# A change to a kernel

A Trainium2 kernel in raw Bass. Each change is traced through the code before it is run; then its result is given, and at the end why.

## The inputs

From the reference program:

~~~python
kernel_name = 'mk_metaformer_d2_conv_nhwc256_r4_7118b2'
~~~

The reference program's inputs, by name, type and shape:

~~~text
x: float32 [8, 56, 56, 64]
L0_conv_qkv_w: float32 [192, 64]
L0_conv_qkv_b: float32 [192]
L0_conv_lepe_w: float32 [64, 1, 3, 3]
L0_conv_lepe_b: float32 [64]
L0_conv_out_w: float32 [64, 64]
L0_conv_out_b: float32 [64]
L0_ffn_router_w: float32 [8, 64]
L0_ffn_w1: float32 [8, 64, 64]
L0_ffn_b1: float32 [8, 64]
L0_ffn_w2: float32 [8, 64, 64]
L0_ffn_b2: float32 [8, 64]
L1_conv_kernel: float32 [3, 3, 64, 64]
L1_ffn_gate_w: float32 [64, 8]
L1_ffn_gate_b: float32 [8]
L1_ffn_W1: float32 [8, 64, 128]
L1_ffn_b1: float32 [8, 128]
L1_ffn_W2: float32 [8, 128, 64]
L1_ffn_b2: float32 [8, 64]
~~~

## The kernel

This version passes the check below. Parts that the changes do not touch are left out, as marked.

~~~python
import concourse.bass as bass
from concourse import mybir
from contextlib import ExitStack
F32 = mybir.dt.float32
U32 = mybir.dt.uint32
BF16 = mybir.dt.bfloat16
ALU = mybir.AluOpType
ACT = mybir.ActivationFunctionType
AX = mybir.AxisListType
B, H, W, C = 8, 56, 56, 64
NWIN = 7
REG = NWIN * NWIN
RH = H // NWIN
RTOK = RH * RH
NHEAD, HD, TOPK = 8, 8, 4
NKEY = TOPK * RTOK
KSEL = NKEY // 8
HP = NHEAD // 2
STRIP = RH * W
NSTRIP = B * NWIN
TILE, NT = 112, 4
NE = 8
PW = W + 2
NREG = B * REG
SLOTS = 2 * NWIN
TURNS = NSTRIP // 2
RING = 7
AHEAD = 5
GONE = -3.0e38
VH = 2 * HD
HQ = 4
GATHER = 16 * (2 * TOPK + 1)
def program(nc, x, out, w):
    ctx = ExitStack()
    with ctx:
        def sb(name, shape, dt=F32):
            return ctx.enter_context(nc.sbuf_tensor(name, shape, dt))
        def pb(name):
            return ctx.enter_context(nc.psum_tensor(name, [128, 512], F32))
        ahead = []
        def sem(name, start=0):
            s = ctx.enter_context(nc.semaphore(name))
            if start:
                ahead.append((s, start))
            return s
        def sems(name, n, start=0):
            return [sem(f"{name}{k}", start) for k in range(n)]
        def alone(eng):
            eng.sem_inc(passed[eng.engine], 1)
        def split(eng, n, by):
            return (n // by, n % by) if isinstance(n, int) else (eng.snap(n // by), eng.snap(n % by))
        def dram(name, shape, dt=F32):
            return nc.dram_tensor(name, shape, dt).ap()
# ... lines 54 to 69 left out
        zpadb = sb("zpadb", [C, B, PW], BF16)
        ident_b = sb("ident_b", [128, 128], BF16)
        sel_b = [sb(f"sel_b{n}", [128, g, 128], BF16) for n, g in ((0, NE // 2), (1, NE))]
        b2_b = [sb(f"b2_b{n}", [128, 3, C], BF16) for n in (0, 1)]
        b2_d = [sb(f"b2_d{n}", [128, C]) for n in (0, 1)]
# ... lines 75 to 131 left out
        s_ps = [pb("s_ps0"), pb("s_ps1")]
        pT_ps, o_ps, a_ps = pb("pT_ps"), pb("o_ps"), pb("a_ps")
        y_ps, h_ps, g_ps = pb("y_ps"), pb("h_ps"), pb("g_ps")
        passed = {e.engine: ctx.enter_context(nc.semaphore(f"passed_{n}")) for n, e in
# ... lines 136 to 159 left out
        b_pt = sem("b_pt")
        b_ptc = sem("b_ptc", 1)
        b_pv = sem("b_pv", RING)
        b_att = sem("b_att", 1)
# ... lines 164 to 178 left out
        def stats(dve, src, st, mv, chain, chained, then):
            for t in range(NT):
                dve.bn_stats(out=st[:, t, :], in_=src[:, t, :]).then_inc(chain, 1)
            for t in range(NT):
                dve.wait_ge(chain, chained + t + 1)
                alone(dve)
                last = dve.bn_aggr(out=mv[:, t, :], in_=st[:, t, :])
            last.then_inc(then, 1)
        def rstd(pool, mv, rs, eps, tmp, tmped, then):
            pool.tensor_scalar(out=rs[:, :], in0=mv[:, :, 1], scalar1=eps, scalar2=1.0,
                               op0=ALU.add, op1=ALU.mult).then_inc(tmp, 1)
            pool.wait_ge(tmp, tmped + 1)
            pool.tensor_tensor(out=rs[:, :], in0=rs[:, :], in1=k["mhalf"][0:TILE, 0:NT],
                               op=ALU.pow).then_inc(then, 1)
        def normalise(eng, src, mv, rs, dst, chain, count, then):
            wide = [TILE, NT, C]
            eng.tensor_tensor(out=dst[:, :, :], in0=src[:, :, :], in1=mv[:, :, 0:1].broadcast_to(wide),
                              op=ALU.subtract).then_inc(chain, 1)
            eng.wait_ge(chain, count)
            alone(eng)
            eng.tensor_tensor(out=dst[:, :, :], in0=dst[:, :, :], in1=rs[:, :].unsqueeze(2).broadcast_to(wide),
                              op=ALU.mult).then_inc(then, 1)
        def to_channels(pe, src, ps):
            for t in range(NT):
                last = pe.transpose(ps[0:C, t * TILE:(t + 1) * TILE], src[:, t, :], k["ident"][0:TILE, 0:TILE])
            return last
        def sp_a(sp, tau, i, step):
# ... lines 206 to 219 left out
                sp.dma_start(q_d[bass.ds(s * NWIN, NWIN)].rearrange("w c h t -> c w (h t)"),
                             a_qe[i][:].rearrange("c w h t -> c w (h t)")).then_inc(put, 16)
                sp.wait_ge(a_ev, 5 * s + 15)
                sp.dma_start(v_d[bass.ds(s * NWIN, NWIN)].rearrange("w t c -> t w c"), a_v[i][:]).then_inc(put, 16)
                sp.dma_start(vpad_d[bass.ds(b, 1), :, bass.ds(y * RH + 1, RH), :].rearrange("a c h w -> (a c) h w"),
                             a_vT[i][:]).then_inc(put, 16)
        def dve_a(dve, tau, i, step):
            s = tau * 2 + i
            if step == 1:
                dve.wait_ge(a_in[i], 16 * (tau + 1))
                dve.wait_ge(a_norm, s + 1)
                alone(dve)
                stats(dve, a_x[i], a_st[i], a_mv[i], a_bn, 4 * s, a_stat)
            if step == 5:
                dve.wait_ge(a_ev, 5 * s + 12)
                dve.wait_ge(a_out[i], 96 * tau + 80)
                dve.tensor_reduce(out=a_sum[i][:, :], in_=a_qk[i][:], op=ALU.add, axis=AX.X).then_inc(a_pool, 1)
        def pool_a(pool, tau, i, step):
            s = tau * 2 + i
            if step == 1:
                pool.wait_ge(a_stat, s + 1)
                alone(pool)
                rstd(pool, a_mv[i], a_rs[i], 1e-6, a_tmp, s, a_rstd)
                pool.wait_ge(a_rstd, s + 1)
                pool.wait_ge(a_ev, 5 * s + 1)
                alone(pool)
                normalise(pool, a_x[i], a_mv[i], a_rs[i], a_xn[i], a_sub, s + 1, a_norm)
        def pe_a(pe, tau, i, step):
            s = tau * 2 + i
            if step == 3:
                pe.wait_ge(a_norm, s + 3)
                alone(pe)
                to_channels(pe, a_xn[i], a_ps).then_inc(a_full, 1)
                pe.wait_ge(a_ev, 5 * s + 11)
                alone(pe)
                pe.matmul(a_ps[:, 0:STRIP], k["wqkv"][:, 0:128], a_xT[i][:, :], start=True, stop=True).then_inc(a_full, 1)
                pe.wait_ge(a_ev, 5 * s + 13)
                alone(pe)
            if step == 4:
                for n in range(NWIN):
                    last = pe.matmul(a_ps[0:RTOK, n * C:(n + 1) * C], a_xT[i][:, n * RTOK:(n + 1) * RTOK],
                                     k["wqkv"][:, 128:192], start=True, stop=True)
                last.then_inc(a_full, 1)
                pe.wait_ge(a_ev, 5 * s + 14)
                alone(pe)
                pe.matmul(a_ps[0:C, 0:STRIP], k["wqkv"][:, 128:192],
                          a_xT[i][:, :].rearrange("c (w h q) -> c h w q", w=NWIN, h=RH),
                          start=True, stop=True).then_inc(a_full, 1)
                pe.wait_ge(a_ev, 5 * s + 15)
                alone(pe)
        def act_a(act, tau, i, step):
            s = tau * 2 + i
            if step == 3:
                act.wait_ge(a_full, 4 * s + 1)
                act.activation(a_xT[i][0:C, :].rearrange("c (w h q) -> c h w q", w=NWIN, h=RH),
                               a_ps[0:C, 0:STRIP].rearrange("c (h w q) -> c h w q", h=RH, w=NWIN), ACT.Copy).then_inc(a_ev, 1)
                act.wait_ge(a_out[i], 96 * tau + 80)
                act.wait_ge(a_full, 4 * s + 2)
                act.wait_ge(a_pool, s + 1)
                act.activation(a_qk[i][:].rearrange("c w t -> c (w t)"), a_ps[:, 0:STRIP], ACT.Copy).then_inc(a_ev, 1)
                for h in range(HQ):
                    last = act.activation(a_qe[i][:, :, h, :], a_ps[0:C, 0:STRIP].rearrange("c (w t) -> c w t", w=NWIN),
                                          ACT.Copy, scale=k["head"][0:C, h:h + 1])
                last.then_inc(a_ev, 1)
            if step == 4:
                act.wait_ge(a_full, 4 * s + 3)
                act.activation(a_v[i][:].rearrange("t w c -> t (w c)"), a_ps[0:RTOK, 0:STRIP], ACT.Copy).then_inc(a_ev, 1)
                act.wait_ge(a_full, 4 * s + 4)
                act.activation(a_vT[i][:, :, 1:W + 1], a_ps[0:C, 0:STRIP].rearrange("c (h w) -> c h w", h=RH),
                               ACT.Copy).then_inc(a_ev, 1)
        def sp_t(sp, tau, i, step, full):
            s = tau * 2 + i
            if step == 0:
                b, _ = split(sp, s, NWIN)
                for j in range(2):
                    strips = TURNS if full else tau + (4, 3 + i)[j]
                    sp.wait_ge(a_out[j], 96 * strips + 80)
                    alone(sp)
                sp.wait_ge(t_ev, s + 1)
                sp.dma_start(t_q[i][:], qr_d[bass.ds(s, 1)].rearrange("a c w -> (a c) w")).then_inc(t_in[i], 16)
                sp.dma_start(t_k[i][:], kr_d[bass.ds(b, 1)].rearrange("a c w -> (a c) w")).then_inc(t_in[i], 16)
        def pe_t(pe, tau, i, step):
            s = tau * 2 + i
            if step == 1:
                pe.wait_ge(t_in[i], 32 * (tau + 1))
                alone(pe)
                pe.matmul(a_ps[0:NWIN, 0:REG], t_q[i][:, :], t_k[i][:, :], start=True, stop=True).then_inc(t_full, 1)
                pe.wait_ge(t_ev, s + 3)
                alone(pe)
        def act_t(act, tau, i, step):
            s = tau * 2 + i
            if step == 1:
                act.wait_ge(t_full, s + 1)
                act.wait_ge(t_idx, s + 1)
                act.activation(t_a[i][:, :], a_ps[0:NWIN, 0:REG], ACT.Copy).then_inc(t_ev, 1)
        def dve_t(dve, tau, i, step):
            s = tau * 2 + i
            if step == 2:
                dve.wait_ge(t_ev, s + 3)
                alone(dve)
                dve.max(out=t_v[i][:, :], in_=t_a[i][:, :]).then_inc(t_max, 1)
                dve.wait_ge(t_used, s + 1)
                dve.wait_ge(t_max, s + 1)
                alone(dve)
                dve.max_index(out=t_i[i][:, :], in_max=t_v[i][:, :], in_values=t_a[i][:, :]).then_inc(t_idx, 1)
        def sp_gather(sp, tau, r):
            reg, slot = tau * SLOTS + r, r % RING
            b, _ = split(sp, reg, REG)
            got, win = b_in[slot], r % NWIN
            if win == 0:
                sp.wait_ge(t_idx, tau * 2 + r // NWIN + 3)
                alone(sp)
            sp.wait_ge(b_pv, reg + 1)
            alone(sp)
            _, best = nc.values_load_multi_w_load_instructions(t_i[(r // NWIN) % 2][win:win + 1, 0:TOPK], engines=[sp.engine],
                                                               min_val=0, max_val=REG - 1)
            for j in range(TOPK):
                src = sp.snap(best[j] + b * REG)
                half = (j % 2) * RTOK
                sp.dma_start(b_k[slot][:, j, :], k_d[bass.ds(src, 1)].rearrange("a c t -> (a c) t")).then_inc(got, 16)
                sp.dma_start(b_v[slot][half:half + RTOK, j // 2, :], v_d[bass.ds(src, 1)].rearrange("a t c -> (a t) c")).then_inc(got, 16)
            sp.dma_start(b_q[slot][:].rearrange("c h t -> c (h t)"),
                         q_d[bass.ds(reg, 1)].rearrange("a c h t -> (a c) (h t)")).then_inc(got, 16)
            if win == NWIN - 1:
                sp.sem_inc(t_used, 1)
        def pe_scores(pe, tau, r):
            reg = tau * SLOTS + r
            pe.wait_ge(b_in[r % RING], GATHER * (tau * 2 + r // RING + 1))
            pe.wait_ge(b_sc, reg + 1)
            alone(pe)
            for t in range(2):
                for g in range(2):
                    part = slice(32 * g, 32 * g + 32)
                    last = pe.matmul(s_ps[g][:, t * NKEY:(t + 1) * NKEY],
                                     b_q[r % RING][part, 2 * t:2 * t + 2, :].rearrange("c h t -> c (h t)"),
                                     b_k[r % RING][part, :, :].rearrange("c j t -> c (j t)"), start=True, stop=True)
            last.then_inc(b_qk, 1)
        def act_scores(act, tau, r):
            reg = tau * SLOTS + r
            act.wait_ge(b_exp, reg + 1)
            act.wait_ge(b_qk, reg + 3)
            for g in range(2):
                last = act.activation(b_s[r % 2][:, 2 * g:2 * g + 2, :].rearrange("p t n -> p (t n)"), s_ps[g][:, :], ACT.Copy)
            last.then_inc(b_sc, 1)
        def dve_select(dve, tau, r):
            reg, p = tau * SLOTS + r, r % 2
            chain = b_chain
            dve.wait_ge(b_sc, reg + 2)
            dve.wait_ge(b_prob, 2 * reg + 2)
            dve.wait_ge(b_sum, reg + 1)
            alone(dve)
            rounds = KSEL // 8
            for rnd in range(rounds):
                src = b_s[p] if rnd == 0 else b_r[p]
                for t in range(HP):
                    if rnd:
                        dve.wait_ge(chain, (2 * rnd - 1) * HP + t)
                        alone(dve)
                    top = dve.max(out=b_v8[p][:, t, 8 * rnd:8 * rnd + 8], in_=src[:, t, :])
                    if (rnd, t) == (0, HP - 1):
                        top.then_inc(b_max, 1)
                    else:
                        top.then_inc(chain, 1)
                for t in range(HP):
                    if (rnd, t) == (0, HP - 1):
                        dve.wait_ge(b_max, reg + 1)
                        alone(dve)
                    else:
                        dve.wait_ge(chain, 2 * rnd * HP + t + (rnd == 0))
                    last = dve.match_replace(out=b_r[p][:, t, :], in_to_replace=b_v8[p][:, t, 8 * rnd:8 * rnd + 8],
                                             in_values=src[:, t, :], imm_value=GONE)
                    if rnd < rounds - 1:
                        last.then_inc(chain, 1)
                    elif t % 2:
                        last.then_inc(b_sel, 1)
            dve.sem_clear(chain)
        def act_exp(act, tau, r):
            reg, p = tau * SLOTS + r, r % 2
            act.wait_ge(b_max, reg + 1)
            act.activation(b_nm[p][:, :], b_v8[p][:, :, 0], ACT.Copy, scale=-1.0).then_inc(b_neg, 1)
            act.wait_ge(b_neg, reg + 1)
            for t in range(HP):
                last = act.activation(b_e[p][:, t, :], b_s[p][:, t, :], ACT.Exp, bias=b_nm[p][:, t:t + 1])
            last.then_inc(b_exp, 1)
        def act_rest(act, tau, r):
            reg, p = tau * SLOTS + r, r % 2
            for half in range(2):
                act.wait_ge(b_sel, 2 * reg + half + 1)
                for t in range(2 * half, 2 * half + 2):
                    last = act.activation(b_r[p][:, t, :], b_r[p][:, t, :], ACT.Exp, bias=b_nm[p][:, t:t + 1])
                last.then_inc(b_rest, 1)
        def act_sum(act, tau, r):
            p = r % 2
            for t in range(HP):
                last = act.activation(b_x8[:, t, :], b_v8[p][:, t, :], ACT.Exp, bias=b_nm[p][:, t:t + 1],
                                      accum_out=b_den[p][:, t:t + 1])
            last.then_inc(b_sum, 1)
        def pool_prob(pool, tau, r):
            reg, p = tau * SLOTS + r, r % 2
            for half in range(2):
                pair = slice(2 * half, 2 * half + 2)
                if half == 0:
                    pool.wait_ge(b_exp, reg + 3)
                    alone(pool)
                pool.wait_ge(b_rest, 2 * reg + half + 1)
                pool.tensor_tensor(out=b_e[p][:, pair, :], in0=b_e[p][:, pair, :], in1=b_r[p][:, pair, :],
                                   op=ALU.subtract).then_inc(b_prob, 1)
        def pool_inverse(pool, tau, r):
            reg, p = tau * SLOTS + r, r % 2
            pool.wait_ge(b_sum, reg + 3)
            alone(pool)
            pool.tensor_tensor(out=b_rec[p][:, :], in0=b_den[p][:, :], in1=k["mone"][:, 0:HP], op=ALU.pow).then_inc(b_inv, 1)
        def pe_turn(pe, tau, r, half):
            reg, p = tau * SLOTS + r, r % 2
            pe.wait_ge(b_prob, 2 * reg + half + 5)
            alone(pe)
            pe.wait_ge(b_ptc, 2 * reg + half + 1)
            alone(pe)
            for t in range(2 * half, 2 * half + 2):
                for c in range(2):
                    col = (t % 2) * 256 + c * 128
                    last = pe.transpose(pT_ps[:, col:col + 128], b_e[p][:, t, c * 128:(c + 1) * 128], k["ident"][:, :])
            last.then_inc(b_pt, 1)
        def act_turn(act, tau, r, half):
            reg = tau * SLOTS + r
            if half == 0:
                act.wait_ge(b_pv, reg + 7)
            act.wait_ge(b_pt, 2 * reg + half + 1)
            act.activation(b_pT[half][:, :], pT_ps[:, :], ACT.Copy).then_inc(b_ptc, 1)
        def pe_values(pe, tau, r):
            reg = tau * SLOTS + r
            pe.wait_ge(b_att, reg + 1)
            alone(pe)
            pe.wait_ge(b_inv, reg + 1)
            alone(pe)
            for t in range(HP):
                pe.matmul(o_ps[32 * t:32 * t + VH, 128:256], b_rec[r % 2][:, t:t + 1].broadcast_to([128, VH]), k["ident"][:, :],
                          start=True, stop=True)
            for half in range(2):
                pe.wait_ge(b_ptc, 2 * reg + half + 2)
                alone(pe)
                for c in range(2):
                    for t in (2 * half, 2 * half + 1):
                        col = (t % 2) * 256 + c * 128
                        last = pe.matmul(o_ps[32 * t:32 * t + VH, 0:128], b_v[r % RING][:, c, t * VH:(t + 1) * VH],
                                         b_pT[half][:, col:col + 128], start=(c == 0), stop=(c == 1))
            last.then_inc(b_pv, 1)
        def act_values(act, tau, r):
            reg, i, win = tau * SLOTS + r, (r // NWIN) % 2, r % NWIN
            act.wait_ge(b_pv, reg + 8)
            act.activation(b_at[i][:, :, :, win * RH:(win + 1) * RH],
                           o_ps[:, 0:256].rearrange("c (j h q) -> c j h q", j=4, h=RH), ACT.Copy).then_inc(b_att, 1)
        NORM = 6
        UP, DOWN, TURN, TURNED, GATE, GATED, LOW, LOWED = 10, 20, 30, 31, 32, 33, 34, 35
        groups = (NE // 2, NE)
        w1, w2, b1 = (k["w1_0"], k["w1_1"]), (k["w2_0"], k["w2_1"]), (k["b1_0"], k["b1_1"])
        gate = (k["gate_0"], k["gate_1"])
        LOADS = (16 * 6, 16 * 4)
        def sp_c(sp, tau, i, step, layer, last):
            S, D = cs[layer], cb_[layer]
            s = tau * 2 + i
            if step == 0:
                b, y = split(sp, s, NWIN)
                got = S["x_in"][i]
                sp.wait_ge(S["free"], s + 1)
                alone(sp)
                if layer == 0:
                    sp.dma_start(D["x"][i][:], x_s[bass.ds(s, 1)].rearrange("a p t c -> (a p) t c")).then_inc(got, 16)
                    pad = vpad_d[bass.ds(b, 1)].rearrange("a c h w -> (a c) h w")
                    sp.dma_start(c_win[i][0:C], pad[:, bass.ds(y * RH, RH + 2), :]).then_inc(got, 16)
                    sp.dma_start(c_win[i][C:128, 0:RH], pad[:, bass.ds(y * RH + 1, RH), :]).then_inc(got, 16)
                    sp.dma_start(c_row[i][0:C], pad[:, bass.ds(y * RH + 2, RH), :]).then_inc(got, 16)
                    sp.dma_start(c_row[i][C:128, :, 0:PW - 1], pad[:, bass.ds(y * RH + 2, RH), 1:PW]).then_inc(got, 16)
                    sp.dma_start(c_cor[i][:], pad[:, bass.ds(y * RH + 2, RH), 2:PW]).then_inc(got, 16)
                else:
                    sp.wait_ge(cs[0]["out"], 16 * s + 32)
                    sp.dma_start(D["x"][i][:], x2_d[bass.ds(s, 1)].rearrange("a p (t c) -> (a p) t c", t=NT)).then_inc(got, 16)
                    sp.wait_ge(cs[0]["pout"], 32 * (2 * TURNS if last else s + 2) + 32)
                    pad = cpad_d[bass.ds(b, 1)].rearrange("a c h w -> (a c) h w")
                    sp.dma_start(c_hm[i][:], pad[0:2 * C, bass.ds(y * RH, RH + 2), :]).then_inc(got, 16)
                    sp.dma_start(c_lo[i][0:C], pad[2 * C:3 * C, bass.ds(y * RH, RH + 2), :]).then_inc(got, 16)
                    sp.dma_start(c_lo[i][C:128, 0:RH], pad[2 * C:3 * C, bass.ds(y * RH + 1, RH), :]).then_inc(got, 16)
            if step == 9:
                b, y = split(sp, s, NWIN)
                sp.wait_ge(S["x2"], s + 2)
                alone(sp)
                if layer == 0:
                    sp.dma_start(x2_d[bass.ds(s, 1)].rearrange("a p (t c) -> (a p) t c", t=NT), D["x2"][:]).then_inc(S["out"], 16)
                    sp.wait_ge(S["pT"], 2 * s + 4)
                    pad = cpad_d[bass.ds(b, 1), :, bass.ds(y * RH + 1, RH), :].rearrange("a c h w -> (a c) h w")
                    sp.dma_start(pad[0:2 * C], c_hmp[:]).then_inc(S["pout"], 16)
                    sp.dma_start(pad[2 * C:3 * C], c_lop[:]).then_inc(S["pout"], 16)
                else:
                    sp.dma_start(out_s[bass.ds(s, 1)].rearrange("a p t c -> (a p) t c"), D["x2"][:]).then_inc(S["out"], 16)
        def pe_c(pe, tau, i, step, layer, other):
            S, O, D, G = cs[layer], cs[1 - layer], cb_[layer], groups[layer]
            s = tau * 2 + i
            if step == 0:
                pe.wait_ge(S["x_in"][i], LOADS[layer] * (tau + 1))
                alone(pe)
                if layer == 0:
                    moving = [c_win[i][:, 0:RH, dx:dx + W] for dx in range(3)] + [c_row[i][:, :, 0:W]]
                    for j in range(4):
                        pe.matmul(h_ps[0:C, 0:STRIP], lepe_tap[:, j, :], moving[j], start=(j == 0), stop=False)
                    pe.matmul(h_ps[0:C, 0:STRIP], lepe_tap[0:C, 4, :], c_cor[i][:], start=False, stop=False)
                    pe.wait_ge(b_nrm, s + 1)
                    alone(pe)
                    for j in range(2):
                        last = pe.matmul(h_ps[0:C, 0:STRIP], k["att"][:, j, :], b_at[i][:, j, :, :], start=False, stop=(j == 1))
                else:
                    for j in range(9):
                        pe.matmul(h_ps[0:C, 0:STRIP], conv_tap[:, j, :], c_hm[i][:, j // 3:j // 3 + RH, j % 3:j % 3 + W],
                                  start=(j == 0), stop=False)
                    for dx in range(3):
                        pe.matmul(h_ps[0:C, 0:STRIP], conv_low[:, dx, :], c_lo[i][:, 0:RH, dx:dx + W], start=False, stop=False)
                        last = pe.matmul(h_ps[0:C, 0:STRIP], conv_low[0:C, 3 + dx, :], c_lo[i][0:C, 2:2 + RH, dx:dx + W],
                                         start=False, stop=(dx == 2))
                last.then_inc(S["y"], 1)
            if step == TURN:
                pe.wait_ge(S["yT"], s + 1)
                alone(pe)
                for t in range(NT):
                    last = pe.transpose(a_ps[0:TILE, t * C:(t + 1) * C], D["yT"][:, t * TILE:(t + 1) * TILE], k["ident"][0:C, 0:C])
                last.then_inc(S["yt"], 1)
            if step == TURNED:
                pe.wait_ge(S["pr"], s + 1)
                alone(pe)
            if step == 2:
                pe.wait_ge(S["norm"], s + 1)
                alone(pe)
                to_channels(pe, D["xn"], g_ps).then_inc(S["xt"], 1)
            if step == GATE:
                pe.wait_ge(S["xT"], s + 1)
                alone(pe)
                for t in range(NT):
                    last = pe.matmul(a_ps[0:TILE, t * NE:(t + 1) * NE], D["xT"][:, t * TILE:(t + 1) * TILE], gate[layer][:, :],
                                     start=True, stop=True)
                last.then_inc(S["lg"], 1)
            if step == GATED:
                pe.wait_ge(S["lc"], s + 1)
                alone(pe)
            if step == 4:
                pe.wait_ge(S["cw"], s + 1)
                alone(pe)
                for t in range(NT):
                    last = pe.matmul(h_ps[0:3 * NE, t * TILE:(t + 1) * TILE], D["cw3"][:, t, :, :].rearrange("p a e -> p (a e)"),
                                     ident_b[0:TILE, 0:TILE], start=True, stop=True)
                last.then_inc(S["ct"], 1)
            if UP <= step < UP + G:
                g = step - UP
                n = s * G + g
                bank = (h_ps, a_ps)[g % 2]
                if g == 0:
                    pe.wait_ge(S["cT"], s + 1)
                    alone(pe)
                pe.wait_ge(S["ge"], n + 1)
                alone(pe)
                pe.matmul(bank[:, 0:STRIP], w1[layer][:, g, :], D["xT"][:, :], start=True, stop=True).then_inc(S["h"], 1)
                pe.wait_ge(S["cb"], n + 1)
                alone(pe)
                pe.matmul(g_ps[:, 0:STRIP], sel_b[layer][:, g, :], D["cwT"][:, :], start=True, stop=True).then_inc(S["h"], 1)
            if DOWN <= step < DOWN + G:
                g = step - DOWN
                if g == 0:
# ... lines 584 to 588 left out
                    for t in range(NT):
                        for part in range(3):
                            pe.matmul(y_ps[0:TILE, t * C:(t + 1) * C], D["cwT"][:, t * TILE:(t + 1) * TILE], b2_b[layer][:, part, :],
                                      start=(t == 0 and part == 0), stop=False, skip_group_check=True)
                pe.wait_ge(S["hc"], s * G + g + 1)
                alone(pe)
                for t in range(NT):
                    last = pe.matmul(y_ps[0:TILE, t * C:(t + 1) * C], D["h"][g % 2][:, t * TILE:(t + 1) * TILE],
                                     w2[layer][:, g, :], start=False, stop=(g == G - 1), skip_group_check=True)
                last.then_inc(S["used"], 1)
            if step == 8 and layer == 0:
                pe.wait_ge(S["part"], s + 2)
                alone(pe)
                for t in range(NT):
                    last = pe.matmul(g_ps[:, t * TILE:(t + 1) * TILE], c_x3[:, t, 0:2, :].rearrange("p a c -> p (a c)"),
                                     ident_b[0:TILE, 0:TILE], start=True, stop=True)
                last.then_inc(S["pt"], 1)
            if step == LOW:
                pe.wait_ge(S["pT"], 2 * s + 3)
                alone(pe)
                for t in range(NT):
                    last = pe.matmul(g_ps[0:C, t * TILE:(t + 1) * TILE], c_x3[:, t, 2, :], ident_b[0:TILE, 0:TILE], start=True, stop=True)
                last.then_inc(S["pt2"], 1)
            if step == LOWED:
                pe.wait_ge(S["pT"], 2 * s + 4)
                alone(pe)
        def act_c(act, tau, i, step, layer):
            S, D, G = cs[layer], cb_[layer], groups[layer]
# ... lines 617 to 657 left out
        def pool_c(pool, tau, i, step, layer):
            S, D, G = cs[layer], cb_[layer], groups[layer]
# ... lines 660 to 694 left out
        def dve_c(dve, tau, i, step, layer):
            S, D, G = cs[layer], cb_[layer], groups[layer]
# ... lines 697 to 700 left out
            def link(ins):
                count[0] += 1
                ins.then_inc(S["chain"], 1)
                dve.wait_ge(S["chain"], count[0])
            def mean_var(src, mv, then):
                for t in range(NT):
                    ins = dve.bn_stats(out=st[:, t, :], in_=src[:, t, :])
                    if t < NT - 1:
                        ins.then_inc(S["chain"], 1)
                        count[0] += 1
                link(ins)
                for t in range(NT):
                    ins = dve.bn_aggr(out=mv[:, t, :], in_=st[:, t, :])
                ins.then_inc(then, 1)
# ... lines 715 to 784 left out
        B_START = 5 * SLOTS
        PLACES = dict(
# ... lines 787 to 808 left out
        Y_LAG = (4, 3)
        def crossings(place):
            return [(r, (r - int(place)) // NWIN) for r in range(SLOTS) if (r - int(place)) % NWIN == 0]
        def turns_of(c):
            return -(c // 2), -((c - NSTRIP) // 2)
        B_TURNS = (B_START // SLOTS, B_START // SLOTS + TURNS)
        MARKS = sorted({B_TURNS[0], B_TURNS[0] + 1, B_TURNS[1] - 1, B_TURNS[1]} |
                       {m for table in PLACES.values() for p in table.values() for _, c in crossings(p) for m in turns_of(c)})
        def steps_at(n, table, slot, lo, hi):
            found = [(p % 1, st, step, c) for (st, step), p in table.items() if lo < p % 1 < hi
                     for r, c in crossings(p) if r == slot and turns_of(c)[0] <= n < turns_of(c)[1]]
            return [f[1:] for f in sorted(found)]
        def run(eng, body):
            for lo, hi in zip(MARKS, MARKS[1:]):
                if hi - lo == 1:
                    body(lo, lo)
                else:
                    with eng.Fori(lo, hi) as n:
                        body(n, lo)
        def steps(eng, name, n, lo, slot, fs, after, before):
            for stage, step, c in steps_at(lo, PLACES[name], slot, after, before):
                tau, i = n + c // 2, c % 2
                args = ()
                if name == "sp" and stage == "t":
                    args = (2 * lo + c + NWIN - 1 >= NSTRIP,)
                if stage in ("c0", "c1"):
                    args = (int(stage[1]),)
                    if name == "sp":
                        args += (2 * lo + c + 2 > NSTRIP,)
                    if name == "pe":
                        o = c + (-Y_LAG[0], Y_LAG[1])[args[0]]
                        o_there = 0 <= 2 * lo + o < NSTRIP
                        args += ((n * 2 + o) if o_there else None,)
                fs[stage[0]](eng, tau, i, step, *args)
        names = list(w)
        with nc.Block() as block:
            @block.sync
            def _(sp):
                for name in names:
                    sp.dma_start(k[name][:], w[name]).then_inc(w_in, 16)
                sp.wait_ge(w_pool, 1)
                for row in (0, PW - 1):
                    sp.dma_start(vpad_d[:, :, row, :].rearrange("b c w -> c b w"), zpad[:]).then_inc(pad_out, 16)
                    for part in range(3):
                        sp.dma_start(cpad_d[:, part * C:(part + 1) * C, row, :].rearrange("b c w -> c b w"),
                                     zpadb[:]).then_inc(pad_out, 16)
                sp.wait_ge(pad_out, 8 * 16)
                for s, start in ahead:
                    sp.sem_inc(s, start)
            @block.gpsimd
            def _(pool):
                pool.memset(zpad[:], 0.0)
                pool.memset(zpadb[:], 0.0).then_inc(w_pool, 1)
                for i in range(2):
                    pool.memset(a_vT[i][:], 0.0)
                pool.memset(c_hmp[:], 0.0)
                pool.memset(c_lop[:], 0.0)
            @block.vector
            def _(dve):
                xTs = a_xT + [cb_[0]["xT"], cb_[1]["xT"]]
                dve.memset(o_ps[:, :], 0.0)
                for d in cb_:
                    dve.memset(d["cwT"][:, :], 0.0)
                for xT in xTs:
                    last = dve.memset(xT[C:128, :], 0.0)
                last.then_inc(w_dve, 1)
                dve.wait_ge(w_dve, 1)
                for xT in xTs:
                    dve.memset(xT[C:C + 1, :], 1.0)
                dve.wait_ge(w_in, 16 * len(names))
                alone(dve)
                up, low = slice(0, C), slice(C, 128)
                for n, (half, tap) in enumerate([(up, dx) for dx in range(3)] + [(low, 3 + dx) for dx in range(3)] +
                                                [(up, 6), (low, 7), (up, 8)]):
                    dve.tensor_scalar(out=lepe_tap[half, (0, 1, 2, 0, 1, 2, 3, 3, 4)[n], :], in0=k["outT"][half, :],
                                      scalar1=k["lepe"][half, tap:tap + 1], scalar2=None, op0=ALU.mult)
                dve.tensor_copy(ident_b[:, :], k["ident"][:, :])
                steps = 1
                def link(ins):
                    nonlocal steps
                    steps += 1
                    ins.then_inc(w_dve, 1)
                    dve.wait_ge(w_dve, steps)
                link(dve.tensor_scalar(out=k["conv"][:, :, :], in0=k["conv"][:, :, :], scalar1=0.0, scalar2=None, op0=ALU.is_ge))
                link(dve.tensor_scalar(out=conv_tap[:, :, :], in0=k["conv"][:, :, :], scalar1=2.0, scalar2=-1.0, op0=ALU.mult, op1=ALU.add))
                dve.tensor_copy(conv_low[up, 0:3, :], conv_tap[up, 0:3, :])
                dve.tensor_copy(conv_low[low, 0:3, :], conv_tap[low, 3:6, :])
                dve.tensor_copy(conv_low[up, 3:6, :], conv_tap[up, 6:9, :])
                for n in (0, 1):
                    b2 = k[f"b2_{n}"]
                    dve.tensor_copy(sel_b[n][:, :, :], k[f"sel_{n}"][:, :, :])
                    link(dve.tensor_copy(b2_b[n][:, 0, :], b2[:, :]))
                    link(dve.tensor_tensor(out=b2_d[n][:, :], in0=b2[:, :], in1=b2_b[n][:, 0, :], op=ALU.subtract))
                    link(dve.tensor_copy(b2_b[n][:, 1, :], b2_d[n][:, :]))
                    link(dve.tensor_tensor(out=b2_b[n][:, 2, :], in0=b2_d[n][:, :], in1=b2_b[n][:, 1, :], op=ALU.subtract))
                dve.wait_ge(w_pe, 1)
                dve.tensor_tensor(out=out_bias[:, :], in0=a_ps[0:C, 0:1], in1=k["outb"][:, :], op=ALU.add)
            @block.tensor
            def _(pe):
                pe.wait_ge(w_in, 16 * len(names))
                alone(pe)
                pe.matmul(a_ps[0:C, 0:1], k["outT"][0:C, :], k["lepeb"][:, :], start=True, stop=True).then_inc(w_pe, 1)
        with nc.Block() as block:
            @block.sync
            def _(sp):
                def turn(n, lo):
                    b, first, last = n - B_TURNS[0], lo == B_TURNS[0], lo == B_TURNS[1] - 1
                    on = B_TURNS[0] <= lo < B_TURNS[1]
                    if first:
                        for r in range(AHEAD):
                            sp_gather(sp, b, r)
                    for r in range(SLOTS):
                        if on:
                            if r + AHEAD < SLOTS or not last:
                                sp_gather(sp, b, r + AHEAD)
                        steps(sp, "sp", n, lo, r, dict(a=sp_a, t=sp_t, c=sp_c), 0, 1)
                run(sp, turn)
                sp.wait_ge(cs[1]["out"], 16 * NSTRIP + 16)
                alone(sp)
                sp.wait_ge(cs[0]["out"], 16 * NSTRIP + 16)
                alone(sp)
                sp.wait_ge(cs[0]["pout"], 32 * NSTRIP + 32)
                alone(sp)
            @block.tensor
            def _(pe):
                fs = dict(a=pe_a, t=pe_t, c=pe_c)
                def turn(n, lo):
                    b, first, last = n - B_TURNS[0], lo == B_TURNS[0], lo == B_TURNS[1] - 1
                    on = B_TURNS[0] <= lo < B_TURNS[1]
                    if first:
                        pe_scores(pe, b, 0)
                        pe_scores(pe, b, 1)
                    for r in range(SLOTS):
                        before = on and (r >= 1 or not first)
                        if before:
                            pe_turn(pe, b, r - 1, 0)
                        if on and (r + 2 < SLOTS or not last):
                            pe_scores(pe, b, r + 2)
                        if before:
                            pe_turn(pe, b, r - 1, 1)
                        steps(pe, "pe", n, lo, r, fs, 0, 0.2)
                        if before:
                            pe_values(pe, b, r - 1)
                        steps(pe, "pe", n, lo, r, fs, 0.2, 1)
                    if last:
                        pe_turn(pe, b, SLOTS - 1, 0)
                        pe_turn(pe, b, SLOTS - 1, 1)
                        pe_values(pe, b, SLOTS - 1)
                run(pe, turn)
            @block.scalar
            def _(act):
                fs = dict(a=act_a, t=act_t, c=act_c)
                def turn(n, lo):
                    b, first, last = n - B_TURNS[0], lo == B_TURNS[0], lo == B_TURNS[1] - 1
                    on = B_TURNS[0] <= lo < B_TURNS[1]
                    if first:
                        act_scores(act, b, 0)
                        act_scores(act, b, 1)
                        act_exp(act, b, 0)
                    for r in range(SLOTS):
                        before = on and (r >= 1 or not first)
                        if before:
                            act_turn(act, b, r - 1, 0)
                        if on:
                            act_rest(act, b, r)
                        if on and (r + 2 < SLOTS or not last):
                            act_scores(act, b, r + 2)
                        if before:
                            act_turn(act, b, r - 1, 1)
                        if on:
                            act_sum(act, b, r)
                        steps(act, "act", n, lo, r, fs, 0, 0.2)
                        if before:
                            act_values(act, b, r - 1)
                        steps(act, "act", n, lo, r, fs, 0.2, 1)
                        if on and (r + 1 < SLOTS or not last):
                            act_exp(act, b, r + 1)
                    if last:
                        act_turn(act, b, SLOTS - 1, 0)
                        act_turn(act, b, SLOTS - 1, 1)
                        act_values(act, b, SLOTS - 1)
                run(act, turn)
            @block.vector
            def _(dve):
                def turn(n, lo):
                    b, first, last = n - B_TURNS[0], lo == B_TURNS[0], lo == B_TURNS[1] - 1
                    on = B_TURNS[0] <= lo < B_TURNS[1]
                    for r in range(SLOTS):
                        if on:
                            dve_select(dve, b, r)
                        steps(dve, "dve", n, lo, r, dict(a=dve_a, t=dve_t, c=dve_c), 0, 1)
                run(dve, turn)
            @block.gpsimd
            def _(pool):
                fs = dict(a=pool_a, c=pool_c)
                def turn(n, lo):
                    b, first, last = n - B_TURNS[0], lo == B_TURNS[0], lo == B_TURNS[1] - 1
                    on = B_TURNS[0] <= lo < B_TURNS[1]
                    for r in range(SLOTS):
                        if on:
                            pool_prob(pool, b, r)
                            pool_inverse(pool, b, r)
                        steps(pool, "pool", n, lo, r, fs, 0, 1)
                run(pool, turn)
def kernel(**inputs):
    import numpy as np
    import concourse.bacc as bacc
    from concourse.bass_utils import run_bass_kernel_spmd as run
    a = {n: np.asarray(v) for n, v in inputs.items()}
    f = np.float32
    lay = {}
    def full(v):
        return np.concatenate([v, np.zeros((128 - len(v),) + v.shape[1:], f)])
    lay["wqkv"] = full(np.concatenate([a["L0_conv_qkv_w"].T, a["L0_conv_qkv_b"][None, :]]))
    lay["outT"] = np.tile(a["L0_conv_out_w"].T, (2, 1))
    att = np.zeros((HP, 32, 2, C), f)
    for half in range(2):
        att[:, half * HD:(half + 1) * HD, half] = a["L0_conv_out_w"].T.reshape(HP, 2, HD, C)[:, half]
    lay["att"] = att.reshape(128, 2, C)
    lay["outb"] = a["L0_conv_out_b"].reshape(C, 1)
    lay["lepe"] = np.tile(a["L0_conv_lepe_w"].reshape(C, 9), (2, 1))
    lay["lepeb"] = a["L0_conv_lepe_b"].reshape(C, 1)
    lay["conv"] = np.tile(a["L1_conv_kernel"].reshape(9, C, C).transpose(1, 0, 2), (2, 1, 1))
    lay["gate_0"] = full(np.concatenate([a["L0_ffn_router_w"].T, np.zeros((1, NE), f)]))
    lay["gate_1"] = full(np.concatenate([a["L1_ffn_gate_w"], a["L1_ffn_gate_b"][None, :]]))
    lay["w1_0"] = full(a["L0_ffn_w1"].reshape(4, 2, C, C).transpose(2, 0, 1, 3).reshape(C, 4, 128))
    lay["b1_0"] = a["L0_ffn_b1"].reshape(4, 128).T
    lay["w2_0"] = a["L0_ffn_w2"].reshape(4, 128, C).transpose(1, 0, 2)
    lay["b2_0"] = full(np.tile(a["L0_ffn_b2"], (3, 1)))
    lay["w1_1"] = full(a["L1_ffn_W1"].transpose(1, 0, 2))
    lay["b1_1"] = a["L1_ffn_b1"].T
    lay["w2_1"] = a["L1_ffn_W2"].transpose(1, 0, 2)
    lay["b2_1"] = full(np.tile(a["L1_ffn_b2"], (3, 1)))
    rows = np.arange(128)
    lay["ident"] = np.eye(128, dtype=f)
    lay["head"] = ((rows // HD % HQ)[:, None] == np.arange(HQ)[None, :]).astype(f) * f(C ** -0.5)
    expert = np.arange(NE)
    expert3 = np.arange(3 * NE) % NE
    lay["sel_0"] = full((expert3[:, None, None] == 2 * np.arange(4)[None, :, None] + (rows // C)[None, None, :]).astype(f))
    lay["sel_1"] = full(np.broadcast_to((expert3[:, None, None] == expert[None, :, None]), (3 * NE, NE, 128)).astype(f))
    lay["iota"] = np.broadcast_to(expert.astype(f), (128, NE))
    lay["mhalf"] = np.full((128, NT), -0.5, f)
    lay["mone"] = np.full((128, NT), -1.0, f)
    nc = bacc.Bacc("TRN2", target_bir_lowering=False, num_devices=1)
    arrays = {"in_x": np.ascontiguousarray(a["x"])}
    x = nc.dram_tensor("in_x", a["x"].shape, F32, kind="ExternalInput").ap()
    w = {}
    for name, v in lay.items():
        v = np.ascontiguousarray(v)
        arrays["in_" + name] = v
        w[name] = nc.dram_tensor("in_" + name, v.shape, F32, kind="ExternalInput").ap()
    out = nc.dram_tensor("out_0", (B, H, W, C), F32, kind="ExternalOutput").ap()
    program(nc, x, out, w)
    r = run(nc, [arrays], core_ids=[0])
    return r.results[0]["out_0"]
~~~

## The check

Each version is built for the chip and then run in the instruction-level simulator with its race detector on. The run must end, and the outputs must be finite and agree with the reference within bounds. A version can fail by a data race, a semaphore race, a deadlock, NaN or inf, wrong values, a read of memory that it has not written, or a refusal by the build. The simulator fills memory that was never written with NaN and refuses most reads of bytes that still belong to an earlier tile. The race detector takes semaphore waits and drains, with what follows from them, as order. Queue order serves between TensorE's matmuls and transposes, except in the row-tile case below; on another engine it does not order a compute instruction's write after an earlier compute instruction's read, whatever the distance. It also counts as data races, when nothing orders them, two engines on one PSUM bank and 32-partition quadrant, reads included; two matmuls from different row tiles of one tiling mode into one bank and quadrant; and two Pool instructions in which different Q7 cores both read or both write the same 16 partitions, the cores being counted from each operand's start partition. A wait on an engine's compute instruction covers its earlier compute instructions. Most reads of SBUF or PSUM bytes last written under another tensor's name are refused, padding included.

## Change 1, to the kernel above

~~~diff
--- before.py
+++ after.py
@@ -429,11 +429,16 @@
             pool.wait_ge(b_sum, reg + 3)
             alone(pool)
             pool.tensor_tensor(out=b_rec[p][:, :], in0=b_den[p][:, :], in1=k["mone"][:, 0:HP], op=ALU.pow).then_inc(b_inv, 1)
+        def pe_keep(pe, ps, n):
+            for _ in range(n):
+                pe.matmul(ps[:, 0:256], ident_b[:, :], sel_b[1][:, 0:2, :].rearrange("p e c -> p (e c)"), start=True, stop=True)
         def pe_turn(pe, tau, r, half):
             reg, p = tau * SLOTS + r, r % 2
+            pe.wait_ge(b_ptc, 2 * reg + half + 1)
+            alone(pe)
+            if half == 0:
+                pe_keep(pe, pT_ps, 8)
             pe.wait_ge(b_prob, 2 * reg + half + 5)
-            alone(pe)
-            pe.wait_ge(b_ptc, 2 * reg + half + 1)
             alone(pe)
             for t in range(2 * half, 2 * half + 2):
                 for c in range(2):
@@ -450,6 +455,7 @@
             reg = tau * SLOTS + r
             pe.wait_ge(b_att, reg + 1)
             alone(pe)
+            pe_keep(pe, o_ps, 8)
             pe.wait_ge(b_inv, reg + 1)
             alone(pe)
             for t in range(HP):
~~~

### Trace

1. Hunks in order.
   - New `pe_keep`: `n` matmuls into `ps[:, 0:256]`, stationary `ident_b[:, :]`, moving `sel_b[1][:, 0:2, :]`, start and stop both set.
   - `pe_turn`: the `b_ptc` wait and its `alone` now come first, then `pe_keep(pe, pT_ps, 8)` for half 0, then the `b_prob` wait with `alone`.
   - `pe_values`: `pe_keep(pe, o_ps, 8)` between the `b_att` and `b_inv` waits.

2. Operands. `ident_b` is [128, 128] BF16. `sel_b[1]` is [128, 8, 128] BF16, so the slice 0:2 is contiguous and flattens to [128, 256]. The output is 128 partitions by 256 fp32, 1 KiB of a 2 KiB bank. Both inputs are SBUF and bf16, legal for TensorE.

3. Who writes those inputs? `dve.tensor_copy(ident_b[:, :], k["ident"][:, :])` and `dve.tensor_copy(sel_b[n][:, :, :], k[f"sel_{n}"][:, :, :])` fill all 128 partitions in the first Block, and `full(...)` pads the source to 128 rows. The second Block starts after it. No printed line writes either again, so no NaN enters.

4. Does the early write to `pT_ps` meet ScalarE's read? `b_ptc` starts at 1 and each `act_turn` adds 1. For reg 0 half 0 the wait is 1, and nothing has been read yet. For reg 1 half 0 it is 3, reached after `act_turn` (0, 0) and (0, 1). For reg 391 half 0 it is 783, that is 782 completions, all earlier turns. The bank has been read out before the first keep matmul, and `act_turn` (reg, 0) needs `b_pt` at 2*reg+1, raised by the later transposes.

5. Do keep values survive in `pT_ps`? Transposes go to columns 0, 128, 256 and 384 of all partitions, covering 0:512. They follow on the same queue, where the Trainium skill's PSUM page says matmuls complete in program order and writes land in issue order. The detector also accepts that order here, since both kinds contract over all 128 rows and no row tile changes.

6. Can swapping the waits deadlock? The transposes needed both `b_prob` and `b_ptc` before and still do; PE increments nothing between the two. The keep matmuls add no wait. Half 1 waits for `b_ptc` at 2*reg+2, given by `act_turn` (reg, 0), whose `b_pt` came from half 0. Thus no new cycle arises. The `alone` calls number the same, so `passed` counts do not move.

7. `o_ps` ordering. `b_att` starts at 1, and `act_values` adds 1. For reg 0 the wait is 1; for reg 1 it is 2, after `act_values(0)`; for reg 391 it is 392, after reg 390. `act_values(reg)` waits for `b_pv` at reg+8, which from 7 needs this very `pe_values`. The ScalarE read cannot overlap the keep in that bank.

8. What lands in `o_ps`? Identity times selector gives out[m, n] = sel[m, n]. With `expert3` = row % 8 for rows below 24, columns 0:128 get 1 at rows 0, 8, 16, and columns 128:256 get 1 at rows 1, 9, 17. Later matmuls overwrite only rows 32t to 32t+15. Rows 16 and 17 keep 1.0 where `dve.memset(o_ps[:, :], 0.0)` had left 0. Is this a wrong value?

9. `act_values` copies all partitions to `b_at`, so the ones reach partitions 16 and 17. The consumer is `k["att"][:, j, :]`. It is built from zeros of (HP, 32, 2, C), filled only at `half * HD:(half + 1) * HD`, rows 0:8 and 8:16 of each 32. Weights at rows 16 and 17 are zero. The producer of `b_nrm` is left out; the normalising operation cannot be checked. Its inputs in these rows are only finite 0 and 1: pad rows of the value half and of the reciprocal half. Previously both were zero, so a divide would already have met 0/0. A finite result times zero adds nothing.

10. Accumulation bits. Each keep closes its group. In quadrant t the reciprocal matmul starts afresh, then c=0 has start True, which by the skill's PSUM page clears the bank's bits in that quadrant and overwrites; c=1 adds to columns 0:128. The two t of a half lie in different quadrants. Nothing from keep is added in.

11. Neighbours: `pe_scores` before uses 32-row tiles but writes `s_ps` banks; the keep bank is never shared with it. The operands of `pe_values` remain behind the same `b_inv` and `b_ptc` waits.

12. Forecast: a pass. The riskiest access is the full-height write to `o_ps`, which replaces zero padding; the zero rows of `att` and the `b_att` wait close it. The residual doubt is the unseen normalisation.

Verdict before the run: it passes the check (chance of passing: 94 in 100).

### Result

The version passed the check. It also gave the right result on a Trainium2 chip.

## Why change 1 passed

A near version failed with a data race:

~~~text
PsumBankConflict: PSUM bank conflict (core 0): Activation READ(o_ps) and the earlier PE WRITE(o_ps) both use PSUM bank 3, partitions 0-31, and nothing orders them: the earlier instruction is PE instruction #241 and engine Activation is only synchronized with PE instructions through #235.
Prior Instruction I-10024 :  PE Matmult out=[dt.float32@o_ps_set+256:[[512, 128], [1, 256]]] in=[dt.bfloat16@sel_b1_set:[[1024, 128], [1, 256]], dt.bfloat16@ident_b_set:[[128, 128], [1, 128]]] start_tensor_calc=True stop_tensor_calc=True tile_size=(128, 128) tile_position=(0, 0) 
[cut]
~~~

From that version to this one:

~~~diff
--- before.py
+++ after.py
@@ -343,7 +343,4 @@
             if win == NWIN - 1:
                 sp.sem_inc(t_used, 1)
-        def pe_keep(pe, n):
-            for _ in range(n):
-                pe.matmul(o_ps[:, 256:512], ident_b[:, :], sel_b[1][:, 0:2, :].rearrange("p e c -> p (e c)"), start=True, stop=True)
         def pe_scores(pe, tau, r):
             reg = tau * SLOTS + r
@@ -433,9 +430,14 @@
             alone(pool)
             pool.tensor_tensor(out=b_rec[p][:, :], in0=b_den[p][:, :], in1=k["mone"][:, 0:HP], op=ALU.pow).then_inc(b_inv, 1)
+        def pe_keep(pe, ps, n):
+            for _ in range(n):
+                pe.matmul(ps[:, 0:256], ident_b[:, :], sel_b[1][:, 0:2, :].rearrange("p e c -> p (e c)"), start=True, stop=True)
         def pe_turn(pe, tau, r, half):
             reg, p = tau * SLOTS + r, r % 2
+            pe.wait_ge(b_ptc, 2 * reg + half + 1)
+            alone(pe)
+            if half == 0:
+                pe_keep(pe, pT_ps, 8)
             pe.wait_ge(b_prob, 2 * reg + half + 5)
-            alone(pe)
-            pe.wait_ge(b_ptc, 2 * reg + half + 1)
             alone(pe)
             for t in range(2 * half, 2 * half + 2):
@@ -454,4 +456,5 @@
             pe.wait_ge(b_att, reg + 1)
             alone(pe)
+            pe_keep(pe, o_ps, 8)
             pe.wait_ge(b_inv, reg + 1)
             alone(pe)
@@ -944,6 +947,4 @@
                     for r in range(SLOTS):
                         before = on and (r >= 1 or not first)
-                        if on:
-                            pe_keep(pe, 6)
                         if before:
                             pe_turn(pe, b, r - 1, 0)
@@ -953,6 +954,4 @@
                             pe_turn(pe, b, r - 1, 1)
                         steps(pe, "pe", n, lo, r, fs, 0, 0.2)
-                        if on:
-                            pe_keep(pe, 8)
                         if before:
                             pe_values(pe, b, r - 1)
~~~

The riskiest place is the full-bank-height `pe_keep(pe, o_ps, 8)`: ScalarE reads `o_ps[:, 0:256]` in `act_values`. The preceding `pe.wait_ge(b_att, reg + 1)` keeps it right. `b_att` starts at 1 and each `act_values` adds 1, so the previous region's read is complete. The next read waits for `b_pv` at reg+8, raised by the last value matmul after these keeps, so they are covered. `pT_ps` is held likewise by `b_ptc` before and `b_pt` after.

In the near version, `pe_keep(pe, 6)` and `pe_keep(pe, 8)` stood outside `pe_values`, before its `b_att` wait, and wrote `o_ps[:, 256:512]`. The message names an Activation READ against PE #241, with ScalarE synchronised only through #235. Likely #241 is a keep from the group of six, issued after the matmul that raised `b_pv`. The `+256` columns gave no protection. The message names only the bank and partitions 0-31 as the shared place, and the skill's PSUM page states the rule: two engines conflict by bank and 32-partition quadrant, whatever the columns.

The leftovers do no harm: ones in rows 16 and 17 meet zero `att` rows, transposes overwrite all of `pT_ps`, and `start=True` begins the real groups afresh.

The trace in hindsight. Step 7 decided it, with steps 4 and 5 for `pT_ps` and steps 8 to 10 for values. One slip: step 6, "PE increments nothing between the two". In the new order one `alone(pe)` stands between the `b_ptc` and `b_prob` waits and raises `passed` by 1. No printed line waits on it, and the same step rightly says that the `alone` calls number the same: `pe_turn` has two before and two after. Recounted and right: 783 with 782 completions, 392 after reg 390, and ones at rows 16 and 17. Step 9 rested on the left-out normalisation; the pass and the chip's right result settle that doubt for the tested inputs.

To carry over. When dummy matmuls are added to keep TensorE busy, check that each group stands after the wait for the last read of its PSUM bank and before the matmul whose increment releases the next read; unused columns of that bank do not help.
